# A change to a kernel

A Trainium2 kernel in raw Bass. Each change is traced through the code before it is run; then its result is given, and at the end why.

## The kernel

This version passes the check below. Parts that the changes do not touch are left out, as marked.

~~~python
from contextlib import ExitStack
import concourse.bass as bass
from concourse import mybir
F32 = mybir.dt.float32
BF16 = mybir.dt.bfloat16
F32R = mybir.dt.float32r
ALU = mybir.AluOpType
ACT = mybir.ActivationFunctionType
AX = mybir.AxisListType
P = 128
D = 256
FT = D // P
H = 16
HD = D // H
SLOT = 32
HG = H // 4
LN_EPS = 1e-5
# ... lines 18 to 22 left out
def head(i, k):
    half = P // 2
# ... lines 25 to 32 stand in the diff
    E1 = TE - P
    DL = a["wdq"].shape[0]
    NR = a["wqr"].shape[0]
# ... lines 36 to 41 stand in the diff
        def sb(name, shape, dt=F32):
            return ctx.enter_context(nc.sbuf_tensor(name, shape, dt))
        def sem(name):
# ... lines 45 to 51 stand in the diff
        ident = sb("ident", [P, P])
        ident_b = sb("ident_b", [P, P], BF16)
# ... lines 54 to 57 left out
        power = sb("power", [P, 2 * H])
# ... lines 59 to 83 left out
        ar = sb("ar", [P, 1])
        sign = sb("sign", [P, 1])
# ... lines 86 to 100 stand in the diff
        ls = sb("ls", [P, 2, 2 * H])
        rs = sb("rs", [P, 2, 2 * H])
# ... lines 103 to 111 left out
        p0 = sb("p0", [P, 4, 4, T])
        p1 = sb("p1", [P, 4, 4, T1])
# ... lines 114 to 119 stand in the diff
        mv2 = sb("mv2", [P, 2, 4, 2])
        ve2 = sb("ve2", [P, 2, 4])
        rstd2 = sb("rstd2", [P, 2, 4])
        hn2 = sb("hn2", [P, 2, 4, D])
        X = sb("X", [P, 2, 3, FT, N2])
        gsum = sb("gsum", [P, 2, FT, 2])
# ... lines 126 to 130 left out
        a2 = sb("a2", [F2, 2, N2])
        a3 = sb("a3", [F3, 2, N2])
        th = sb("th", [P, 2, N2])
        base = sb("base", [P, 2, FT, N2])
        u0 = sb("u0", [P, 2, N2])
        u1 = sb("u1", [P, 2, N2])
# ... lines 137 to 143 stand in the diff
        s_cp = sem("pool_constants")
# ... lines 145 to 151 stand in the diff
        bn_done = sem("bn_done")
        mv_ready = sem("mv_ready")
        ve_done = sem("ve_done")
        rstd_done = sem("rstd_done")
        hn_ready = sem("hn_ready")
        hnT_done = sem("hnT_transposed")
        hnT_ready = sem("hnT_ready")
        qkv_done = sem("qkv_done")
        qkv_ready = sem("qkv_ready")
# ... lines 161 to 174 left out
        mxT_ready = sem("mxT_ready")
# ... lines 176 to 191 left out
        h1_ready = sem("h1_ready")
        pool_waits = sem("pool_waits")
        dve_waits = sem("dve_waits")
# ... lines 195 to 206 left out
        def pairs(eng, body):
            if PAIRS == 1:
                body(0, False, False)
            else:
                body(0, False, True)
                if PAIRS > 2:
                    with eng.Fori(1, PAIRS - 1) as i:
                        body(i, True, True)
                body(PAIRS - 1, True, False)
        def state(cyc):
            return 2 - cyc % 2 if cyc else 0
# ... lines 218 to 225 stand in the diff
            (wqr[:], a["wqr"]), (wkr[:], a["wkr"]), (woT[:], a["woT"]),
            (cn_w1[:], a["cn_w1"].rearrange("(t p) m -> p t m", p=P)),
# ... lines 228 to 232 left out
            (cn_b4[:, 0:1], a["cn_b4"].partition_broadcast(P)),
            (gc_w1[:], a["gc_w1"].rearrange("(t p) m -> p t m", p=P)),
            (gc_w2[:], a["gc_w2"]), (gc_w3[:], a["gc_w3"]),
            (gc_b1[:], a["gc_b1"].rearrange("(p o) -> p o", o=1)),
            (gc_b2[:], a["gc_b2"].rearrange("(p o) -> p o", o=1)),
# ... lines 238 to 245 stand in the diff
            with eng.Fori(0, B // 2 - 1) as i:
                step(i * 2 + 2, 0, True, True, True)
                step(i * 2 + 3, 1, True, True, True)
            step(B, 0, False, True, True)
            step(B + 1, 1, False, False, True)
        def later(m, n):
# ... lines 252 to 279 stand in the diff
                sp.wait_ge(h1_stored[par], 16 * B + 1)
            def load2(dst, i, c, s):
                for t in range(2):
                    src = h1_dram[:, t * P:t * P + TS[t], :].rearrange("(g n) p d -> g p n d", n=2)
                    sp.dma_start(dst[0:TS[t], c, t, :, :], src[i * 2 + c]).then_inc(s[c], 16)
# ... lines 285 to 287 left out
            def store_out(i, c):
                for t in range(2):
                    sp.wait_ge(y_ready[c], i * 2 + t + 1)
                    dst = out[:, t * P:t * P + TS[t], :].rearrange("(g n) p d -> g p n d", n=2)
                    sp.dma_start(dst[i * 2 + c], hk[0:TS[t], c, t, :, :]).then_inc(out_stored[c], 16)
            def next_hl(i):
                for c in range(2):
                    sp.wait_ge(hn2_ready[c], i * 4)
                    load2(hl, i, c, hl_loaded)
            def store_and_next_hk(i):
                for c in range(2):
                    store_out(i, c)
                    sp.wait_ge(out_stored[c], i * 32 + 32)
# ... lines 301 to 310 left out
            for c in range(2):
                sp.wait_ge(out_stored[c], 32 * PAIRS)
        @block.gpsimd
        def _(pool):
            g = nc.gpsimd
            g.memset(ident[:], 0.0).then_inc(s_cp, 1)
# ... lines 317 to 319 left out
            g.memset(power[:], -0.5).then_inc(s_cp, 1)
            g.memset(rms_eps[:], RMS_EPS).then_inc(s_cp, 1)
            for par in range(2):
                g.memset(ve[:, par, :], 0.0).then_inc(h1_stored[par], 1)
# ... lines 324 to 329 left out
                            pattern=[[0, 2], [-1, E1]], channel_multiplier=1).then_inc(s_cp, 1)
            g.affine_select(out=sign[:], in_=sign[:], compare_op=ALU.is_ge, fill=-1.0, base=P // 2 - 1,
# ... lines 332 to 344 stand in the diff
                g.affine_select(out=v, in_=v, compare_op=ALU.is_ge, fill=0.0, base=0,
                                pattern=[[0, HG], [1, P]], channel_multiplier=-1).then_inc(m_done, 1)
                wait(e_done, m * 12 + 3 * i + 3)
                v = p1[:T1, i, :, :]
                g.affine_select(out=v, in_=v, compare_op=ALU.is_ge, fill=0.0, base=0,
                                pattern=[[0, HG], [1, T1]], channel_multiplier=-1).then_inc(m_done, 1)
            def residual(m, par):
# ... lines 352 to 357 stand in the diff
                     .then_inc(h1_ready, 1)
# ... lines 359 to 371 stand in the diff
                g.tensor_scalar(ve2[:, c, :], mv2[:, c, :, 1], LN_EPS, None, ALU.add).then_inc(ve2_done[c], 1)
                pool.wait_ge(ve2_done[c], i + 1)
                g.tensor_tensor(rstd2[:, c, :], ve2[:, c, :], power[:, 0:4], ALU.pow).then_inc(rstd2_done[c], 1)
            with pool.Fori(0, PAIRS) as i:
# ... lines 376 to 378 left out
        def _(act):
            s = nc.scalar
            def copy(o, i_):
                return s.activation(o, i_, ACT.Copy)
            def exps(m, i):
                for jj in range(2):
                    act.wait_ge(t_done, m * 12 + 3 * i + jj + 1)
                    s.activation(p0[:, i, 2 * jj:2 * jj + 2, :],
                                 ps[:, TT[jj], 0:2 * TE].rearrange("p (a b) -> p a b", b=TE)[:, :, 0:T],
                                 ACT.Exp).then_inc(e_done, 1)
# ... lines 389 to 399 stand in the diff
                act.wait_ge(qkv_done, m * 4 + 2 * t + f + 1)
                s.activation(sq[:M, t, :, 8 * f:8 * f + 8, :], bank[:, Q:K + 1], ACT.Square).then_inc(sq_ready, 1)
                copy(qkv[:M, par, t, :, 8 * f:8 * f + 8, 0:HD], bank).then_inc(qkv_ready, 1)
            def rms(m, t):
                M = TS[t]
# ... lines 405 to 410 left out
            def q_high_part(m, par, t):
# ... lines 412 to 414 left out
                copy(q2[:M, t, :, 0:3:2, :], x_.to_broadcast([M, H, 2, HD])).then_inc(q_high, 1)
# ... lines 416 to 424 left out
            def ctx1(m):
                act.wait_ge(pv_done, m * 2 + 2)
                copy(ctxT[:, 2:4, :], ps[:, W[0], 0:N2].rearrange("p (a b) -> p a b", b=T))\
                    .then_inc(ctx1_ready, 1)
            def step(n, par, new, old, late):
                if late:
                    ctx1(n - 2)
# ... lines 432 to 444 stand in the diff
                if new:
                    qkv_copy(n, par, 1, 0)
                if old:
                    exps(n - 1, 2)
                if new:
# ... lines 450 to 452 left out
                if old:
                    exps(n - 1, 3)
                if new:
                    q_high_part(n, par, 1)
            s.add_instruction(mybir.InstLoadActFuncSet(name=nc.get_next_instruction_name(), ins=[], outs=[],
# ... lines 458 to 463 stand in the diff
                    act.wait_ge(x_done[c], i * 2 + f + 1)
                    copy(X[:, c, 0, f, :], ps[:, 4 * c + f, 0:N2]).then_inc(x_ready[c], 1)
            def gnet(i, c, l):
                act.wait_ge(g_done[c], i * 3 + l + 1)
                if l == 0:
                    s.activation(ga1[:, c, :], ps[:G1, 4 * c + 3, 0:2], ACT.Gelu, bias=gc_b1[:, 0:1],
                                 scale=1.0 / T).then_inc(g_ready[c], 1)
# ... lines 471 to 531 left out
        @block.vector
        def _(dve):
# ... lines 534 to 540 stand in the diff
            dve.wait_ge(s_cv, 2)
# ... lines 542 to 548 stand in the diff
            v.tensor_copy(ident_b[:], ident[:]).then_inc(s_cv, 1)
            v.tensor_copy(ident_r[:], ident[:]).then_inc(s_cv, 1)
            v.tensor_copy(cn_w4r[:], cn_w4[:, 0:1].to_broadcast([F3, P]))
            v.tensor_copy(gc_w3r[:], gc_w3[:, 0:1].to_broadcast([G2, P]))
            v.tensor_scalar(cn_b4[:, 1:2], cn_b4[:, 0:1], 0.5, None, ALU.mult)
            v.tensor_scalar(gc_b3[:, 1:2], gc_b3[:, 0:1], 0.5, None, ALU.mult)
            v.tensor_scalar(c_tf[:], sign[:], ar[:, 0:1], 0.3, ALU.mult, ALU.mult).then_inc(s_cv, 1)
            v.tensor_scalar(c_gf[:], sign[:], ar[:, 0:1], 0.7, ALU.mult, ALU.mult).then_inc(s_cv, 1)
            v.tensor_scalar(c_base[:], sign[:], 0.1, None, ALU.mult).then_inc(s_cv, 1)
            dve.wait_ge(s_pw, 4)
            v.tensor_copy(small[:, Q, :], ps[:HD, 0, 0:HD]).then_inc(s_pwc, 1)
            v.tensor_copy(small[:, K, :], ps[:HD, 1, 0:HD]).then_inc(s_pwc, 1)
            v.tensor_copy(a_v[:], ps[:HD, 2, 0:HD]).then_inc(s_pwc, 1)
# ... lines 562 to 586 stand in the diff
            def rms_sum(m, t):
                M = TS[t]
                dve.wait_ge(sq_ready, m * 4 + 2 * t + 2)
                v.tensor_reduce(ss[:M, t, :], sq[:M, t].rearrange("p s h d -> p (s h) d"), AX.X, ALU.add)\
                 .then_inc(ss_ready, 1)
            def rms_mul(m, par, t):
# ... lines 593 to 599 left out
                v.tensor_tensor(y2[:M, t, :], y, y, ALU.mult).then_inc(y2_ready, 1)
                dve.wait_ge(xh_ready, n)
                dve.wait_ge(y2_ready, n)
                v.tensor_tensor(y2[:M, t, :], y2[:M, t, :], xh[:M, t, :], ALU.mult).then_inc(y2x_ready, 1)
# ... lines 604 to 609 left out
                v.tensor_tensor(qk, qk, r, ALU.mult).then_inc(qk_normed, 1)
            def k_sum(m, par, t):
# ... lines 612 to 616 left out
                v.tensor_tensor(k, k, wk, ALU.mult).then_inc(kw_done, 1)
                dve.wait_ge(kw_done, n)
                v.tensor_tensor(k, k, qkv[:M, par, t, R, :, 0:HD], ALU.add).then_inc(k_ready, 1)
# ... lines 620 to 625 left out
            def q_low_part(m, par, t):
                M = TS[t]
                dve.wait_ge(q_high, m * 2 + t + 1)
                v.tensor_tensor(q2[:M, t, :, 1, :], qkv[:M, par, t, Q, :, 0:HD], q2[:M, t, :, 0, :].bitcast(F32),
                                ALU.subtract).then_inc(q2_ready, 1)
# ... lines 631 to 639 left out
            def attend(m):
                for t in range(2):
# ... lines 642 to 646 left out
                    if isinstance(m, int):
                        dve.wait_ge(h1_ready, m * 2 + t - 1)
                    r = rden[:M, t, :].rearrange("p (h o) -> p h o", o=1).to_broadcast([M, H, HD])
                    v.tensor_tensor(att[:M, t, :].rearrange("p (h d) -> p h d", d=HD), c[:, :, 0:HD], r,
                                    ALU.mult).then_inc(att_ready, 1)
            def maxima(m, i):
                n = m * 12 + 3 * i
                dve.wait_ge(s_done, n + 1)
                v.tensor_reduce(mx[:, 0, head(i, 0)[2]:head(i, 3)[2] + 1:2], ps[:, SA, :].rearrange("p (a b) -> p a b", b=P),
                                AX.X, ALU.max, negate=True).then_inc(s_max, 1)
                for jj in range(2):
                    dve.wait_ge(s_done, n + 2 + jj)
                    v.tensor_reduce(mx[:T1, 1, head(i, 2 * jj)[2]:head(i, 2 * jj + 1)[2] + 1:2],
                                    ps[:T1, SB[jj], 0:2 * TE].rearrange("p (a b) -> p a b", b=TE),
                                    AX.X, ALU.max, negate=True).then_inc(s_max, 1)
            def step(n, par, new, old, late):
                if late:
# ... lines 664 to 689 stand in the diff
                    rms_sum(n, 1)
                if old:
                    ctx0(n - 1)
                if new:
                    rms_mul(n, par, 1)
# ... lines 695 to 700 stand in the diff
                for k in range(4):
                    t, n = divmod(k, 2)
                    v.bn_stats(st2[:TS[t], c, k, :], hl[:TS[t], c, t, n, :]).then_inc(bn2_done[c], 1)
                dve.wait_ge(bn2_done[c], i * 4 + 4).then_inc(dve_waits, 1)
                for k in range(4):
                    M = TS[k // 2]
                    v.bn_aggr(mv2[:M, c, k, :], st2[:M, c, k, :]).then_inc(mv2_ready[c], 1)
            def apply2(i, c, first):
# ... lines 709 to 711 left out
                for k in range(4):
                    t, n = divmod(k, 2)
                    M = TS[t]
                    v.tensor_scalar(hn2[:M, c, k, :], hl[:M, c, t, n, :], mv2[:M, c, k, 0:1],
                                    rstd2[:M, c, k:k + 1], ALU.subtract, ALU.mult).then_inc(hn2_ready[c], 1)
            def gsums(i, c):
                dve.wait_ge(x_ready[c], i * 2 + 2)
                v.tensor_reduce(gsum[:, c, :, :], X[:, c, 0, :, :].rearrange("p f (n t) -> p (f n) t", t=T), AX.X,
                                ALU.add).then_inc(gsum_ready[c], 1)
# ... lines 721 to 724 left out
            def update(i, c, cyc, first):
                n = i * CYCLES + cyc + 1
                old, new = X[:, c, state(cyc)], X[:, c, state(cyc + 1)]
# ... lines 728 to 791 left out
        def _(pe):
            t_ = nc.tensor
            pe.wait_ge(s_w, N_W)
            t_.matmul(ps[:HD, 0, 0:HD], wdq[:], wuqT[:], start=True, stop=True).then_inc(s_pw, 1)
            for c in range(2):
                mm = t_.matmul(ps[:HD, 1, 0:HD], wdkv[:, c, :], wukvT[:, c, 0:HD], start=c == 0, stop=c == 1)
            mm.then_inc(s_pw, 1)
            for c in range(2):
                mm = t_.matmul(ps[:HD, 2, 0:HD], wukvT[:, c, HD:2 * HD], wdkv[:, c, :], start=c == 0, stop=c == 1)
            mm.then_inc(s_pw, 1)
            t_.matmul(ps[:HD, 3, 0:HD], wkr[:], wqr[:], start=True, stop=True).then_inc(s_pw, 1)
            pe.wait_ge(s_pwc, 3)
            t_.matmul(ps[:HD, 4, 0:HD], a_v[:], woT[:], start=True, stop=True).then_inc(s_pw, 1)
# ... lines 805 to 832 stand in the diff
                again = i > 0 or later(m, 1)
                def products(b, ks, width, keys, queries):
                    M = keys.stop - keys.start
                    for x_, k in enumerate(ks):
                        rows, j, h = head(i, k)
                        t_.matmul(ps[:M, b, x_ * width:x_ * width + width], kT[rows, j, keys], qT[rows, j, queries],
                                  start=x_ == 0, stop=False)
                def less_max(b, ks, width, keys, queries):
                    M = keys.stop - keys.start
                    for x_, k in enumerate(ks):
                        rows, j, h = head(i, k)
                        mm = t_.matmul(ps[:M, b, x_ * width:x_ * width + width],
                                       ident_r[:, h:h + 1].to_broadcast([P, M]), mxT[:, queries],
                                       start=False, stop=k == ks[-1])
                    mm.then_inc(t_done, 1)
                first = [(TT[jj], (2 * jj, 2 * jj + 1), TE, slice(0, P), slice(0, TE)) for jj in range(2)]
# ... lines 849 to 853 left out
                if i == 0:
                    pe.wait_ge(mxT_ready, m + 1)
# ... lines 856 to 861 left out
            def pv(m, par, jj):
                pe.wait_ge(m_done, m * 8 + 4 * jj + 4)
                for j2 in range(2):
# ... lines 865 to 869 left out
                    for i in range(4):
                        mm = t_.matmul(ps[SLOT * i:SLOT * i + SLOT, W[1 - jj], j2 * T + P:j2 * T + T],
                                       qkv[:T1, par, 1, V, 4 * j + i, :], p1[:T1, j // 2 * 2 + i % 2, (4 * j + i) % 8 // 2, :], start=False, stop=True,
                                       tile_position=(0, SLOT * i))
                mm.then_inc(pv_done, 1)
            def qk_transpose(x2, banks, b):
                for j2 in range(2):
                    h = 2 * (2 * b + j2)
                    for t in range(2):
                        M = (P, E1)[t]
                        mm = t_.transpose(ps[:, banks[b], j2 * TE + t * P:j2 * TE + t * P + M].bitcast(F32R),
                                          x2[:M, t, h:h + 2, :, :].rearrange("p h s d -> p (h s d)"),
                                          ident_r[:M, :M])
                mm.then_inc(qk_transposed, 1)
            def ctx_transpose(m, t):
                M = TS[t]
                for j in range(4):
                    mm = t_.transpose(ps[:M, TT[t], j * P:j * P + P], ctxT[:, j, t * P:t * P + M], ident[:, :])
                mm.then_inc(ctx_transposed, 1)
            def scores(m, i):
# ... lines 890 to 892 left out
                for k in range(4):
                    rows, j, h = head(i, k)
# ... lines 895 to 898 left out
                for jj in range(2):
                    if i > 0:
                        pe.wait_ge(s_max, n - 1 + jj)
                    bank = ps[:T1, SB[jj], 0:2 * TE].rearrange("p (a b) -> p a b", b=TE)
                    for x_ in range(2):
                        rows, j, h = head(i, 2 * jj + x_)
# ... lines 905 to 921 stand in the diff
                    pv(n - 2, par, 1)
                if old:
                    if not late:
                        pe.wait_ge(qkv_ready, n * 4)
                    pe.wait_ge(q2_ready, o * 2 + 2)
                    qk_transpose(q2, QB, 0)
# ... lines 928 to 935 stand in the diff
                    ctx_transpose(n - 2, 0)
                    ctx_transpose(n - 2, 1)
                if old:
# ... lines 939 to 1000 stand in the diff
                for f in range(FT):
                    for k in range(4):
                        t, n = divmod(k, 2)
                        M = TS[t]
                        mm = t_.transpose(ps[:, 4 * c + f, n * T + t * P:n * T + t * P + M],
                                          hn2[:M, c, k, f * P:f * P + P], ident[:M, :M])
                    mm.then_inc(x_done[c], 1)
            def gnet(i, c, l):
                b = 4 * c + 3
                if l == 0:
                    pe.wait_ge(gsum_ready[c], i + 1)
                    for f in range(FT):
                        mm = t_.matmul(ps[:G1, b, 0:2], gc_w1[:, f, :], gsum[:, c, f, :], start=f == 0,
                                       stop=f == FT - 1)
                else:
                    pe.wait_ge(g_ready[c], i * 3 + l)
                    mm = t_.matmul(ps[:G2, b, 0:2], gc_w2[:], ga1[:, c, :], start=True, stop=True) if l == 1 else \
                        t_.matmul(ps[:, b, 0:2], gc_w3r[:], ga2[:, c, :], start=True, stop=True)
                mm.then_inc(g_done[c], 1)
            def layer(i, c, cyc, l, prev=True, nxt=True):
                n = (i * CYCLES + cyc) * 5
                last = cyc == CYCLES - 1
                if l == 0:
                    if last and nxt:
                        pe.wait_ge(x_ready[c], i * 2 + 4)
                    for f in range(FT):
# ... lines 1027 to 1030 left out
                        for mt in range(2):
                            mm = t_.matmul(ps[:, 4 * c + mt, 0:N2], cn_w1[:, f, mt * P:mt * P + P],
# ... lines 1033 to 1035 left out
                elif l == 1:
                    if cyc == 0 and prev:
                        pe.wait_ge(y_ready[c], i * 2)
                    for f in range(2):
                        pe.wait_ge(l_ready[c], n + f + 1)
                        mm = t_.matmul(ps[:, 4 * c + 2, 0:N2], cn_w2[:, f, :], a1[:, c, f, :], start=f == 0, stop=f == 1)
# ... lines 1042 to 1051 left out
            def y_transpose(i, c, nxt):
# ... lines 1053 to 1056 left out
                for t in range(2):
                    M = TS[t]
                    for n in range(2):
                        for f in range(FT):
                            mm = t_.transpose(ps[:M, 4 * c + 2 + t, n * D + f * P:n * D + f * P + P],
# ... lines 1062 to 1104 left out
def kernel(**inputs):
# ... lines 1106 to 1110 left out
    x = np.asarray(inputs["x"])
    B, C, Hh, Ww = x.shape
# ... lines 1113 to 1122 stand in the diff
        "wdq": lay("attn_W_DQ"), "wuqT": lay("attn_W_UQ").T,
        "wdkv": lay("attn_W_DKV").reshape(2, P, HD).transpose(1, 0, 2),
        "wukvT": lay("attn_W_UKV").T.reshape(2, P, 2 * HD).transpose(1, 0, 2),
        "wqr": lay("attn_W_QR"), "wkr": lay("attn_W_KR"), "woT": lay("attn_W_O").T,
# ... lines 1127 to 1138 left out
    shape = (B, gh * gw + 1, D)
# ... lines 1140 to 1143 left out
~~~

## The check

Each version is built for the chip and then run in the instruction-level simulator with its race detector on. The run must end, and the outputs must be finite and agree with the reference within bounds. A version can fail by a data race, a semaphore race, a deadlock, NaN or inf, wrong values, a read of memory that it has not written, or a refusal by the build. The simulator fills memory that was never written with NaN and refuses most reads of bytes that still belong to an earlier tile. The race detector takes semaphore waits and drains, with what follows from them, as order. Queue order serves between TensorE's matmuls and transposes, except in the row-tile case below; on another engine it does not order a compute instruction's write after an earlier compute instruction's read, whatever the distance. It also counts as data races, when nothing orders them, two engines on one PSUM bank and 32-partition quadrant, reads included; two matmuls from different row tiles of one tiling mode into one bank and quadrant; and two Pool instructions in which different Q7 cores both read or both write the same 16 partitions, the cores being counted from each operand's start partition. A wait on an engine's compute instruction covers its earlier compute instructions. Most reads of SBUF or PSUM bytes last written under another tensor's name are refused, padding included.

## Change 1, to the kernel above

~~~diff
--- before.py
+++ after.py
@@ -25,8 +25,10 @@
     j, g = 4 * (i // 2) + k, i % 2
     return slice(half * g, half * g + half), j, 2 * j + g
 def build(nc, a, out):
-    B, _, KT, NP = a["x"].shape
-    T = NP + 1
+    NG, _, KT, GW = a["x"].shape
+    B, T, _ = out.shape
+    NT = GW // P
+    NTILES = NG * NT
     TS = [P, T - P]
     T1 = TS[1]
     TE = T + T % 2
@@ -36,6 +38,8 @@
     F1, F2, F3 = a["cn_w1"].shape[1], a["cn_w2"].shape[1], a["cn_w3"].shape[1]
     G1, G2 = a["gc_w1"].shape[1], a["gc_w2"].shape[1]
     N2 = 2 * T
+    h_dram = nc.dram_tensor("h_scratch", (NG * GW, D), F32, kind="Internal").ap()
+    hnT_dram = nc.dram_tensor("hnT_scratch", (P, FT, NG * GW), F32, kind="Internal").ap()
     h1_dram = nc.dram_tensor("h1_scratch", (B, T, D), F32, kind="Internal").ap()
     ctx = ExitStack()
     with ctx:
@@ -45,7 +49,8 @@
             return ctx.enter_context(nc.semaphore(name))
         ps = ctx.enter_context(nc.psum_tensor("ps", [P, 8, 512], F32))
         w_tok = sb("w_tok", [P, KT, D])
-        tok_add = sb("tok_add", [P, 2, D])
+        tok_b = sb("tok_b", [P, D])
+        cls_h = sb("cls_h", [P, D])
         w_qkv = sb("w_qkv", [P, 4, 8, HD])
         wk_row = sb("wk_row", [P, HD])
         wq_row = sb("wq_row", [P, HD])
@@ -86,15 +91,13 @@
         c_tf = sb("c_tf", [P, 1])
         c_gf = sb("c_gf", [P, 1])
         c_base = sb("c_base", [P, 1])
-        xb = sb("xb", [P, 2, KT, T])
+        cls_st = sb("cls_st", [P, 6])
+        cls_mv = sb("cls_mv", [P, 2])
+        cls_r = sb("cls_r", [P, 2])
+        cls_hn = sb("cls_hn", [P, D])
+        hnT = sb("hnT", [P, 2, FT, T])
         h = sb("h", [P, 2, 2, D])
         h1 = sb("h1", [P, 2, 2, D])
-        st = sb("st", [P, 2, 6])
-        mv = sb("mv", [P, 2, 2])
-        ve = sb("ve", [P, 2, 1])
-        rstd = sb("rstd", [P, 2, 1])
-        hn = sb("hn", [P, 2, D])
-        hnT = sb("hnT", [P, FT, T])
         qkv = sb("qkv", [P, 2, 2, 4, H, SLOT])
         sq = sb("sq", [P, 2, 2, H, HD])
         ss = sb("ss", [P, 2, 2 * H])
@@ -114,6 +117,17 @@
         ctxT = sb("ctxT", [P, HG, T])
         rden = sb("rden", [P, 2, H])
         att = sb("att", [P, 2, D])
+        with ExitStack() as first:
+            def sb0(name, shape, dt=F32):
+                return first.enter_context(nc.sbuf_tensor(name, shape, dt))
+            xg = sb0("xg", [P, 2, KT, GW])
+            hg = sb0("hg", [P, 2, NT, D])
+            hnTg = sb0("hnTg", [P, 2, FT, GW])
+            st = sb0("st", [P, 2, 6])
+            mv = sb0("mv", [P, 2, 2])
+            ve = sb0("ve", [P, 2, 1])
+            rstd = sb0("rstd", [P, 2, 1])
+            hn = sb0("hn", [P, 2, D])
         hl = sb("hl", [P, 2, 2, 2, D])
         hk = sb("hk", [P, 2, 2, 2, D])
         st2 = sb("st2", [P, 2, 4, 6])
@@ -137,7 +151,7 @@
         SA, SB, TT, TK, W = 0, (1, 2), (3, 4), 5, (6, 7)
         QB = (TK, W[1], TT[0], TT[1])
         KB = (SB[0], SB[1], W[0], TK)
-        TOK = (SA, W[0])
+        TOK, TOKT = (0, 1), (2, 3)
         WQ = ((W[0], W[1]), (W[1], W[0]))
         s_w = sem("weights_loaded")
         s_blk = sem("qkv_blocks_loaded")
@@ -145,7 +159,14 @@
         s_cv = sem("dve_constants")
         s_pw = sem("weight_products_ready")
         s_pwc = sem("weight_products_copied")
-        x_loaded = [sem("x_loaded0"), sem("x_loaded1")]
+        xg_loaded = [sem("xg_loaded0"), sem("xg_loaded1")]
+        hg_stored = [sem("hg_stored0"), sem("hg_stored1")]
+        hnTg_stored = [sem("hnTg_stored0"), sem("hnTg_stored1")]
+        hnT_loaded = [sem("hnT_loaded0"), sem("hnT_loaded1")]
+        h_loaded = [sem("h_loaded0"), sem("h_loaded1")]
+        s_cls = sem("cls_rows_loaded")
+        cls_bn, cls_mv_ready, cls_ve, cls_rstd = sem("cls_bn"), sem("cls_mv"), sem("cls_ve"), sem("cls_rstd")
+        cls_hn_ready, cls_T, cls_ready = sem("cls_hn"), sem("cls_transposed"), sem("cls_ready")
         h1_stored = [sem("h1_stored0"), sem("h1_stored1")]
         tok_done = sem("tok_done")
         h_ready = sem("h_ready")
@@ -218,8 +239,8 @@
         block = ctx.enter_context(nc.Block())
         small_w = [
             (w_tok[:], a["w_tok"]),
-            (tok_add[:, 0, :], a["tok_b"].partition_broadcast(P)),
-            (tok_add[:, 1, :], a["tok_b"].partition_broadcast(P)),
+            (tok_b[:], a["tok_b"].partition_broadcast(P)),
+            (cls_h[:], a["cls"].partition_broadcast(P)),
             (wk_row[:], a["wk"].partition_broadcast(P)),
             (wq_row[:], a["wq"].partition_broadcast(P)),
             (wdq[:], a["wdq"]), (wuqT[:], a["wuqT"]), (wdkv[:], a["wdkv"]), (wukvT[:], a["wukvT"]),
@@ -238,8 +259,13 @@
             (gc_b3[:, 0:1], a["gc_b3"].partition_broadcast(P)),
             (ar[:], a["ar"].partition_broadcast(P)),
         ]
-        N_CV = 15
-        N_W = 16 * (len(small_w) + 1)
+        N_CV = 14
+        N_W = 16 * len(small_w)
+        def groups(eng, body):
+            body(0, 0, 0)
+            with eng.Fori(0, (NG - 1) // 2) as i:
+                body(i * 2 + 1, 1, i)
+                body(i * 2 + 2, 0, i + 1)
         def images(eng, step):
             step(0, 0, True, False, False)
             step(1, 1, True, True, False)
@@ -252,28 +278,63 @@
             return not isinstance(m, int) or m >= n
         @block.sync
         def _(sp):
-            for dst, src in small_w:
-                sp.dma_start(dst, src).then_inc(s_w, 16)
-            sp.wait_ge(s_w, N_W - 16)
-            sp.dma_start(tok_add[0:1, 0, :], a["cls"]).then_inc(s_w, 16)
-            def load_x(m, par):
-                sp.dma_start(xb[:, par, :, 1:T], a["x"][m]).then_inc(x_loaded[par], 16)
+            def load_xg(g, par):
+                sp.dma_start(xg[:, par, :, :], a["x"][g]).then_inc(xg_loaded[par], 16)
+            def store_hg(g, par):
+                sp.wait_ge(h_ready, g * NT + NT)
+                sp.dma_start(h_dram.rearrange("(g t p) d -> g p t d", p=P, t=NT)[g], hg[:, par, :, :])\
+                  .then_inc(hg_stored[par], 16)
+            def store_hnTg(g, par):
+                sp.wait_ge(hnT_ready, g * NT + NT)
+                sp.dma_start(hnT_dram.rearrange("p f (g n) -> g p f n", n=GW)[g], hnTg[:, par, :, :])\
+                  .then_inc(hnTg_stored[par], 16)
+            def load_image(m, par):
+                sp.dma_start(hnT[:, par, :, 1:T], hnT_dram.rearrange("p f (m n) -> m p f n", n=T - 1)[m])\
+                  .then_inc(hnT_loaded[par], 16)
+                rows = h_dram.rearrange("(m n) d -> m n d", n=T - 1)[m]
+                sp.dma_start(h[1:P, par, 0, :], rows[0:P - 1, :]).then_inc(h_loaded[par], 16)
+                sp.dma_start(h[0:T1, par, 1, :], rows[P - 1:T - 1, :]).then_inc(h_loaded[par], 16)
             def store_h1(m, par):
                 sp.wait_ge(h1_ready, m * 2 + 1)
                 sp.dma_start(h1_dram[m, 0:P, :], h1[:, par, 0, :]).then_inc(h1_stored[par], 16)
                 sp.wait_ge(h1_ready, m * 2 + 2)
                 sp.dma_start(h1_dram[m, P:T, :], h1[0:T1, par, 1, :]).then_inc(h1_stored[par], 16)
-            load_x(0, 0)
-            load_x(1, 1)
+            load_xg(0, 0)
+            for dst, src in small_w:
+                sp.dma_start(dst, src).then_inc(s_w, 16)
+            load_xg(1, 1)
+            for par in range(2):
+                sp.dma_start(h[0:1, par, 0, :], a["cls"]).then_inc(s_cls, 16)
             sp.wait_ge(s_cv, 1)
             sp.wait_ge(s_pwc, 5)
             for n in range(8):
                 sp.dma_start(w_qkv[HD * n:HD * n + HD, :, n, :], small[:, :, :]).then_inc(s_blk, 16)
+            def group(g, par, first, more):
+                if not first:
+                    store_hnTg(g - 1, 1 - par)
+                store_hg(g, par)
+                if more:
+                    sp.wait_ge(tok_done, g * NT + NT)
+                    load_xg(g + 2, par)
+            group(0, 0, True, True)
+            with sp.Fori(0, (NG - 3) // 2) as i:
+                group(i * 2 + 1, 1, False, True)
+                group(i * 2 + 2, 0, False, True)
+            group(NG - 2, 1, False, False)
+            sp.wait_ge(hnTg_stored[0], 16)
+            sp.wait_ge(hg_stored[0], 16)
+            for m in range(2):
+                load_image(m, m)
+            group(NG - 1, 0, False, False)
+            store_hnTg(NG - 1, 0)
+            for par in range(2):
+                sp.wait_ge(hnTg_stored[par], 16 * ((NG + 1 - par) // 2))
+                sp.wait_ge(hg_stored[par], 16 * ((NG + 1 - par) // 2))
             with sp.Fori(0, B // 2 - 1) as i:
                 for par in range(2):
-                    sp.wait_ge(tok_done, i * 4 + 2 * par + 2)
-                    load_x(i * 2 + 2 + par, par)
                     store_h1(i * 2 + par, par)
+                    sp.wait_ge(qkv_done, i * 8 + 4 * par + 4)
+                    load_image(i * 2 + 2 + par, par)
             store_h1(B - 2, 0)
             store_h1(B - 1, 1)
             for par in range(2):
@@ -332,13 +393,14 @@
                             pattern=[[0, 1]], channel_multiplier=-1).then_inc(s_cp, 1)
             def wait(semaphore, value):
                 pool.wait_ge(semaphore, value).then_inc(pool_waits, 1)
-            def norm(m, t):
-                M = TS[t]
-                n = m * 2 + t + 1
-                wait(mv_ready, n)
-                g.tensor_scalar(ve[:M, t, :], mv[:M, t, 1:2], LN_EPS, None, ALU.add).then_inc(ve_done, 1)
-                pool.wait_ge(ve_done, n)
-                g.tensor_tensor(rstd[:M, t, :], ve[:M, t, :], power[:M, 0:1], ALU.pow).then_inc(rstd_done, 1)
+            def norm(n, k):
+                wait(mv_ready, n + 1)
+                g.tensor_scalar(ve[:, k, :], mv[:, k, 1:2], LN_EPS, None, ALU.add).then_inc(ve_done, 1)
+                pool.wait_ge(ve_done, n + 1)
+                g.tensor_tensor(rstd[:, k, :], ve[:, k, :], power[:, 0:1], ALU.pow).then_inc(rstd_done, 1)
+            def group(g_, par, k):
+                for t in range(NT):
+                    norm(g_ * NT + t, t % 2)
             def select(m, i):
                 wait(e_done, m * 12 + 3 * i + 2)
                 v = p0[:, i, :, 0:P]
@@ -352,6 +414,8 @@
                 for t in range(2):
                     M = TS[t]
                     pool.wait_ge(att_ready, m * 2 + t + 1)
+                    if t == 0:
+                        wait(h_loaded[par], m * 16 + 32 - 16 * par)
                     if later(m, 2):
                         pool.wait_ge(h1_stored[par], m * 16 - 16 * par + 1)
                     g.tensor_tensor(h1[:M, par, t, :], h[:M, par, t, :], att[:M, t, :], ALU.add)\
@@ -359,13 +423,16 @@
             def step(n, par, new, old, late):
                 if late:
                     residual(n - 2, par)
-                if new:
-                    norm(n, 0)
-                    norm(n, 1)
                 if old:
                     for i in range(4):
                         select(n - 1, i)
             pool.wait_ge(s_w, N_W)
+            pool.wait_ge(cls_mv_ready, 1)
+            g.tensor_scalar(cls_r[:, 0:1], cls_mv[:, 1:2], LN_EPS, None, ALU.add).then_inc(cls_ve, 1)
+            pool.wait_ge(cls_ve, 1)
+            g.tensor_tensor(cls_r[:, 1:2], cls_r[:, 0:1], power[:, 0:1], ALU.pow).then_inc(cls_rstd, 1)
+            pool.wait_ge(s_cls, 32)
+            groups(pool, group)
             images(pool, step)
             def norm2(i, c):
                 wait(mv2_ready[c], i * 4 + 4)
@@ -389,11 +456,13 @@
                 act.wait_ge(t_done, m * 12 + 3 * i + 3)
                 s.activation(p1[:T1, i, :, :], ps[:T1, TK, 0:4 * E1].rearrange("p (a b) -> p a b", b=E1)[:, :, 0:T1],
                              ACT.Exp).then_inc(e_done, 1)
-            def hnT_copy(m, t):
-                act.wait_ge(hnT_done, m * 2 + t + 1)
-                a, b = t * P, t * P + TS[t]
-                copy(hnT[:, :, a:b], ps[:, W[1 - t], 0:N2].rearrange("p (f n) -> p f n", f=FT)[:, :, a:b])\
-                    .then_inc(hnT_ready, 1)
+            def group(g, par, k):
+                for t in range(NT):
+                    act.wait_ge(hnT_done, g * NT + t + 1)
+                    if t == 0 and later(k, 1):
+                        act.wait_ge(hnTg_stored[par], k * 16)
+                    copy(hnTg[:, par, :, t * P:t * P + P],
+                         ps[:, TOKT[t % 2], 0:FT * P].rearrange("p (f n) -> p f n", f=FT)).then_inc(hnT_ready, 1)
             def qkv_copy(m, par, t, f):
                 M = TS[t]
                 bank = ps[:M, WQ[t][f], :].rearrange("p (s h d) -> p s h d", s=4, d=HD)
@@ -432,13 +501,11 @@
                 if old:
                     qkT_copy(n - 1)
                 if new:
-                    hnT_copy(n, 0)
                     qkv_copy(n, par, 0, 0)
                     qkv_copy(n, par, 0, 1)
                 if old:
                     exps(n - 1, 0)
                 if new:
-                    hnT_copy(n, 1)
                     rms(n, 0)
                 if old:
                     exps(n - 1, 1)
@@ -458,6 +525,11 @@
                                                        engine=s.engine, act_func_set_id=LN_EXP_SET))
             act.wait_ge(s_cv, N_CV)
             act.wait_ge(s_cp, 10)
+            act.wait_ge(cls_T, 1)
+            for par in range(2):
+                copy(hnT[:, par, :, 0:1],
+                     ps[:, TOKT[1], 0:FT * P].rearrange("p (f n) -> p f n", f=FT)[:, :, 0:1]).then_inc(cls_ready, 1)
+            groups(act, group)
             images(act, step)
             def x_copy(i, c):
                 for f in range(FT):
@@ -534,7 +606,6 @@
             v = nc.vector
             v.memset(w_qkv[:], 0.0).then_inc(s_cv, 1)
             v.memset(qkv[:], 0.0).then_inc(s_cv, 1)
-            v.memset(xb[:, :, :, 0:1], 0.0).then_inc(s_cv, 1)
             v.memset(mxT[:].bitcast(F32), 0.0).then_inc(s_cv, 1)
             v.memset(q2[:].bitcast(F32), 0.0).then_inc(s_cv, 1)
             v.memset(k2[:].bitcast(F32), 0.0).then_inc(s_cv, 1)
@@ -542,7 +613,7 @@
             v.memset(qkv[:, :, :, V, :, HD:HD + 1].rearrange("p a t h o -> p (a t) h o"), 1.0).then_inc(s_cv, 1)
             dve.wait_ge(s_w, N_W)
             v.tensor_scalar(wq_row[:], wq_row[:], float(HD) ** -0.5, None, ALU.mult).then_inc(s_cv, 1)
-            dve.wait_ge(s_cv, 8)
+            dve.wait_ge(s_cv, 7)
             v.tensor_tensor(wk_row[:], wk_row[:], wq_row[:], ALU.mult).then_inc(s_cv, 1)
             dve.wait_ge(s_cp, 10)
             v.memset(mv2[:], 1.0).then_inc(s_cv, 1)
@@ -562,25 +633,31 @@
             v.tensor_tensor(small[:, R, :], ps[:HD, 3, 0:HD], wq_row[:HD, :], ALU.mult).then_inc(s_pwc, 1)
             dve.wait_ge(s_pw, 5)
             v.tensor_copy(small[:, V, :], ps[:HD, 4, 0:HD]).then_inc(s_pwc, 1)
-            def embed(m, par, t):
-                M = TS[t]
-                dve.wait_ge(tok_done, m * 2 + t + 1)
-                if later(m, 2):
-                    dve.wait_ge(h1_ready, m * 2 + t - 3)
-                v.tensor_tensor(h[:M, par, t, :], ps[:M, TOK[t], 0:D], tok_add[:M, t, :], ALU.add)\
-                 .then_inc(h_ready, 1)
-            def stats(m, par, t):
-                M = TS[t]
-                n = m * 2 + t + 1
-                dve.wait_ge(h_ready, n)
-                v.bn_stats(st[:M, t, :], h[:M, par, t, :]).then_inc(bn_done, 1)
-                dve.wait_ge(bn_done, n).then_inc(dve_waits, 1)
-                v.bn_aggr(mv[:M, t, :], st[:M, t, :]).then_inc(mv_ready, 1)
-            def hn_apply(m, par, t):
-                M = TS[t]
-                dve.wait_ge(rstd_done, m * 2 + t + 1)
-                v.tensor_scalar(hn[:M, t, :], h[:M, par, t, :], mv[:M, t, 0:1], rstd[:M, t, :],
+            def embed(n, par, t):
+                dve.wait_ge(tok_done, n + 1)
+                v.tensor_tensor(hg[:, par, t, :], ps[:, TOK[t % 2], 0:D], tok_b[:], ALU.add).then_inc(h_ready, 1)
+            def stats(n, par, t):
+                dve.wait_ge(h_ready, n + 1)
+                v.bn_stats(st[:, t % 2, :], hg[:, par, t, :]).then_inc(bn_done, 1)
+                dve.wait_ge(bn_done, n + 1).then_inc(dve_waits, 1)
+                v.bn_aggr(mv[:, t % 2, :], st[:, t % 2, :]).then_inc(mv_ready, 1)
+            def hn_apply(n, par, t):
+                dve.wait_ge(rstd_done, n + 1)
+                if later(n, 2):
+                    dve.wait_ge(hnT_done, n - 1)
+                v.tensor_scalar(hn[:, t % 2, :], hg[:, par, t, :], mv[:, t % 2, 0:1], rstd[:, t % 2, :],
                                 ALU.subtract, ALU.mult).then_inc(hn_ready, 1)
+            def group(g, par, k):
+                for t in range(NT):
+                    n = g * NT + t
+                    if t == 0 and later(k, 1):
+                        dve.wait_ge(hg_stored[par], k * 16)
+                    embed(n, par, t)
+                    stats(n, par, t)
+                    if t:
+                        hn_apply(n - 1, par, t - 1)
+                    elif later(g, 1):
+                        hn_apply(n - 1, 1 - par, NT - 1)
             def mxT_copy(m):
                 dve.wait_ge(mx_transposed, m + 1)
                 v.tensor_copy(mxT[:H, 0:T], ps[:H, SA, 0:T]).then_inc(mxT_ready, 1)
@@ -664,26 +741,11 @@
                     attend(n - 2)
                 if old:
                     kT_copy(n - 1)
-                if new:
-                    embed(n, par, 0)
-                    stats(n, par, 0)
-                if old:
-                    maxima(n - 1, 0)
-                if new:
-                    hn_apply(n, par, 0)
-                if old:
-                    maxima(n - 1, 1)
-                if new:
-                    embed(n, par, 1)
-                if old:
-                    maxima(n - 1, 2)
-                    maxima(n - 1, 3)
-                if new:
-                    stats(n, par, 1)
-                if old:
+                if old:
+                    for i in range(4):
+                        maxima(n - 1, i)
                     mxT_copy(n - 1)
                 if new:
-                    hn_apply(n, par, 1)
                     rms_sum(n, 0)
                     rms_mul(n, par, 0)
                     k_sum(n, par, 0)
@@ -695,6 +757,15 @@
                     k_sum(n, par, 1)
                     q_low_part(n, par, 0)
                     q_low_part(n, par, 1)
+            dve.wait_ge(s_w, N_W)
+            v.bn_stats(cls_st[:], cls_h[:]).then_inc(cls_bn, 1)
+            dve.wait_ge(cls_bn, 1)
+            v.bn_aggr(cls_mv[:], cls_st[:]).then_inc(cls_mv_ready, 1)
+            dve.wait_ge(cls_rstd, 1)
+            v.tensor_scalar(cls_hn[:], cls_h[:], cls_mv[:, 0:1], cls_r[:, 1:2], ALU.subtract, ALU.mult)\
+             .then_inc(cls_hn_ready, 1)
+            groups(dve, group)
+            hn_apply(NTILES - 1, 0, NT - 1)
             images(dve, step)
             def stats2(i, c):
                 dve.wait_ge(hl_loaded[c], i * 32 + 32)
@@ -805,28 +876,35 @@
             pe.wait_ge(s_cv, N_CV)
             pe.wait_ge(s_pwc, 5)
             pe.wait_ge(s_cp, 10)
-            def tok(m, par, t, ks=None):
-                M = TS[t]
-                for k in range(KT) if ks is None else ks:
-                    mm = t_.matmul(ps[:M, TOK[t], 0:D], xb[:, par, k, t * P:t * P + M], w_tok[:, k, :],
+            def tok(par, t):
+                for k in range(KT):
+                    mm = t_.matmul(ps[:, TOK[t % 2], 0:D], xg[:, par, k, t * P:t * P + P], w_tok[:, k, :],
                                    start=k == 0, stop=k == KT - 1)
-                if ks is None or KT - 1 in ks:
-                    mm.then_inc(tok_done, 1)
+                mm.then_inc(tok_done, 1)
+            def hn_transpose(n, t):
+                pe.wait_ge(hn_ready, n + 1)
+                if later(n, 2):
+                    pe.wait_ge(hnT_ready, n - 1)
+                for f in range(FT):
+                    mm = t_.transpose(ps[:, TOKT[t % 2], f * P:f * P + P], hn[:, t % 2, f * P:f * P + P], ident[:, :])
+                mm.then_inc(hnT_done, 1)
+            def group(g, par, k):
+                pe.wait_ge(xg_loaded[par], k * 16 + 16)
+                for t in range(NT):
+                    n = g * NT + t
+                    if later(g, 1) or t >= 2:
+                        pe.wait_ge(h_ready, n - 1)
+                    tok(par, t)
+                    if later(g, 1) or t >= 2:
+                        hn_transpose(n - 2, t)
             def mx_transpose(m):
                 for t in range(2):
                     M = TS[t]
                     mm = t_.transpose(ps[:H, SA, t * P:t * P + M], mx[:M, t, :], ident[:M, :M])
                 mm.then_inc(mx_transposed, 1)
-            def hn_transpose(m, t):
+            def project(m, par, t, f):
                 M = TS[t]
-                pe.wait_ge(hn_ready, m * 2 + t + 1)
-                for f in range(FT):
-                    mm = t_.transpose(ps[:, W[1 - t], f * T + t * P:f * T + t * P + M],
-                                      hn[:M, t, f * P:f * P + P], ident[:M, :M])
-                mm.then_inc(hnT_done, 1)
-            def project(m, t, f):
-                M = TS[t]
-                t_.matmul(ps[:M, WQ[t][f], :], hnT[:, f, t * P:t * P + M],
+                t_.matmul(ps[:M, WQ[t][f], :], hnT[:, par, f, t * P:t * P + M],
                           w_qkv[:].rearrange("p s h d -> p (s h d)"), start=True, stop=True).then_inc(qkv_done, 1)
             def scoresT(m, i):
                 n = m * 12 + 3 * i
@@ -905,17 +983,8 @@
                         t_.matmul(bank[:, x_, :], qT[rows, j, P:T], kT[rows, j, :], start=x_ == 0, stop=False)
                     t_.matmul(bank[:, :, P:TE], ident_b[:T1, :T1], mask1[:T1], start=False, stop=True)\
                       .then_inc(s_done, 1)
-            cuts = (0, 3, 3, 4, 5, KT)
-            TOK0 = [range(x, y) for x, y in zip(cuts, cuts[1:])]
             def step(n, par, new, old, late):
                 o, opar = n - 1, 1 - par
-                if new:
-                    pe.wait_ge(x_loaded[par], n * 8 + 16 - 8 * par)
-                    if later(n, 1):
-                        pe.wait_ge(h_ready, n * 2 - 1)
-                    if late:
-                        pe.wait_ge(mxT_ready, n - 1)
-                    tok(n, par, 0, TOK0[0])
                 if late:
                     if old:
                         pe.wait_ge(qkv_ready, n * 4)
@@ -928,8 +997,6 @@
                     if late:
                         pe.wait_ge(ctx0_ready, n - 1)
                     qk_transpose(q2, QB, 1)
-                if new:
-                    tok(n, par, 0, TOK0[1])
                 if late:
                     pe.wait_ge(ctx0_ready, n - 1)
                     pe.wait_ge(ctx1_ready, n - 1)
@@ -939,62 +1006,50 @@
                     pe.wait_ge(k2_ready, o * 2 + 2)
                     qk_transpose(k2, KB, 0)
                     qk_transpose(k2, KB, 1)
-                if new:
-                    tok(n, par, 0, TOK0[2])
-                if old:
                     if late:
                         pe.wait_ge(att_ready, o * 2)
                     qk_transpose(q2, QB, 2)
                     qk_transpose(q2, QB, 3)
-                if new:
-                    tok(n, par, 0, TOK0[3])
-                if old:
                     pe.wait_ge(qT_ready, o * 4 + 1)
                     qk_transpose(k2, KB, 2)
                     qk_transpose(k2, KB, 3)
-                if new:
-                    tok(n, par, 0, TOK0[4])
-                if old:
                     pe.wait_ge(qT_ready, o * 4 + 4)
                     pe.wait_ge(kT_ready, o * 4 + 4)
-                for i in range(4):
-                    if new and i < 3:
-                        tok(n, par, 1, range(i * KT // 3, (i + 1) * KT // 3))
-                    if new and i == 0:
-                        pe.wait_ge(h_ready, n * 2 + 1)
-                    if new and i == 3:
-                        hn_transpose(n, 0)
-                    if old:
+                    for i in range(4):
                         scores(o, i)
                 if new:
                     if not old:
                         pe.wait_ge(s_blk, 128)
-                    pe.wait_ge(h_ready, n * 2 + 2)
-                    pe.wait_ge(hnT_ready, n * 2 + 1)
-                    project(n, 0, 0)
-                    project(n, 0, 1)
+                    pe.wait_ge(hnT_loaded[par], n * 8 + 16 - 8 * par)
+                    project(n, par, 0, 0)
+                    project(n, par, 0, 1)
                 if old:
                     pe.wait_ge(s_max, o * 12 + 12)
                     mx_transpose(o)
                     scoresT(o, 0)
-                if new:
-                    pe.wait_ge(qkv_ready, n * 4 + 1)
-                    hn_transpose(n, 1)
-                if old:
                     scoresT(o, 1)
                 if new:
-                    pe.wait_ge(hnT_ready, n * 2 + 2)
                     pe.wait_ge(qkv_ready, n * 4 + 2)
-                    project(n, 1, 0)
+                    project(n, par, 1, 0)
                 if old:
                     scoresT(o, 2)
                 if new:
-                    project(n, 1, 1)
+                    project(n, par, 1, 1)
                 if old:
                     if new:
                         pe.wait_ge(qkv_ready, n * 4 + 3)
                     pv(o, opar, 0)
                     scoresT(o, 3)
+            pe.wait_ge(cls_hn_ready, 1)
+            for f in range(FT):
+                mm = t_.transpose(ps[:, TOKT[1], f * P:f * P + P], cls_hn[:, f * P:f * P + P], ident[:, :])
+            mm.then_inc(cls_T, 1)
+            pe.wait_ge(cls_ready, 2)
+            groups(pe, group)
+            for t in (2, 3):
+                hn_transpose(NTILES - 4 + t, t)
+            pe.wait_ge(h_ready, NTILES)
+            pe.wait_ge(hnT_ready, NTILES)
             images(pe, step)
             def x_transpose(i, c):
                 pe.wait_ge(hn2_ready[c], i * 4 + 4)
@@ -1113,10 +1168,11 @@
     S = 16
     gh, gw = Hh // S, Ww // S
     KT = C * S * S // P
-    patches = x.reshape(B, C, gh, S, gw, S).transpose(0, 1, 3, 5, 2, 4).reshape(B, KT, P, gh * gw)
+    GW = 4 * P
+    patches = x.reshape(B, C, gh, S, gw, S).transpose(1, 3, 5, 0, 2, 4).reshape(KT, P, -1, GW)
     w = lay("tok_W")
     arrays = {
-        "x": patches.transpose(0, 2, 1, 3),
+        "x": patches.transpose(2, 1, 0, 3),
         "cls": np.asarray(inputs["cls_tok"]).reshape(1, D),
         "w_tok": w.T.reshape(KT, P, D).transpose(1, 0, 2),
         "tok_b": lay("tok_b"),
~~~

### Trace

Step 1. Hunks in diff order.
- `build` head: shapes now come from `NG`, `GW = 512` and `out.shape`; `NT = 4`, `NTILES = NG*NT`.
- New DRAM scratch `h_dram` and `hnT_dram`.
- `tok_add` becomes `tok_b` and `cls_h`.
- `xb` and the old `st..hn` go; the `cls_*` tiles arrive, and `hnT` gains a parity.
- `with ExitStack() as first:` scopes `xg, hg, hnTg, st, mv, ve, rstd, hn`; it closes before `hl`, `hk`, `st2`, `mv2` and so on are allocated.
- PSUM: `TOK = (0,1)`, `TOKT = (2,3)`.
- New semaphores for groups and the class row.
- `small_w` list, `N_CV = 14`, `N_W`, and the `groups` helper.
- SP: group loads, group stores and per-image loads.
- Pool: `norm` per tile, an `h_loaded` wait in `residual`, a class-row preamble.
- ACT: `group` copies to `hnTg`; class column into `hnT`.
- DVE: `xb` memset removed, `wait_ge(s_cv, 7)`, `embed/stats/hn_apply` per tile.
- PE: `tok`, `hn_transpose`, `group`; token pieces leave `step`.
- Host: `patches` regrouped in 512 columns.

Step 2. Semaphore counts on constants. The removed `xb` memset carried one `s_cv`, and both `N_CV` 15→14 and the wait 8→7 drop by one. `N_W = 16 * len(small_w)` matches the dropped extra class DMA. These agree.

Step 3. `groups` on PE, first trips. Group 0, par 0: `xg_loaded[0] >= 16`. Tiles 0 and 1 run freely; tile 2 waits `h_ready >= 1`, tile 3 waits `h_ready >= 2`, which is the bank user two tiles back. Then `hn_transpose(0)` waits `hn_ready >= 1`. On DVE, `hn_apply(0)` comes after `embed(1)` and `stats(1)`, which need only `tok_done >= 2`. No cycle appears. Does the tail agree? The tail transposes tiles NTILES-2 and NTILES-1, and DVE adds `hn_apply(NTILES - 1, 0, 3)`. The tile count closes for odd `NG`; the dimension that fixes `NG` is not printed (B=128 with 196 patches would give 49).

Step 4. SP loop. `group(0)` waits `h_ready >= 4`, stores, waits `tok_done >= 4`, loads group 2. The loop loads up to group `NG-1`, and `group(NG-2)` and `group(NG-1)` load nothing. Buffer reuse: `embed` at t=0 waits `hg_stored[par] >= 16k`, the ACT copy waits `hnTg_stored[par] >= 16k`, and the reload of `xg` waits `tok_done`. Images 0 and 1 are loaded after group 0's stores: for 196 patches the two take 392 columns, below 512, and both `hnTg_stored[0]` and `hg_stored[0]` are waited. These are ordered by `sp.wait_ge(hnTg_stored[0], 16)` and its neighbour.

Step 5. Image phase. `load_image(i*2+2+par, par)` follows `store_h1`, which waits for `h1_ready` (Pool has then read `h`), and `qkv_done >= 8i+4par+4` (PE has then read `hnT`). Pool's wait `h_loaded[par] >= m*16 + 32 - 16*par` is 32 for m=0, 32 for m=1 and 64 for m=2: two DMAs per image, full counts. Column 0 of `hnT` is ACT's, once, and the loads write only `1:T`. Row 0 of `h` is awaited by `pool.wait_ge(s_cls, 32)`. Nothing is open here.

Step 6. Reused bytes. `first` is closed before `hl`, so its space is free for the tensors that follow; that is the hunk's purpose. What are the offsets from the start of the freed space? The old token cuts end `(…, 4, 5, KT)`, and `KT = C*S*S//P = 6` for three channels. `xg` is 2*6*512*4 = 24576 bytes, parity 0 at 0..12287, parity 1 at 12288..24575. Then come `hg` 8192, `hnTg` 8192, small ones and `hn` 2048.
The later tensors, as printed in order: `hl` 2*2*2*256*4 = 8192, `hk` 8192, `st2` 2*4*6*4 = 192, so `mv2` begins at 16576 and takes 64 bytes. That lies inside `xg` parity 1, k = (16576-12288)//2048 = 2. Rounding of allocations by a few tens of bytes does not move it out.

Step 7. Who writes `mv2` early? An unchanged line near the edited DVE preamble does: `v.memset(mv2[:], 1.0).then_inc(s_cv, 1)`, behind `dve.wait_ge(s_w, N_W)`, `dve.wait_ge(s_cv, 7)` and `dve.wait_ge(s_cp, 10)`. In the earlier version `mv2` had bytes of its own from the start, so an early memset was harmless; now those bytes are `xg` during the token phase.

Step 8. Is that memset ordered with the DMA that fills `xg` parity 1? SP issues `load_xg(0, 0)`, then all of `small_w`, then `load_xg(1, 1)`, with no wait in front. `load_xg(1, 1)` increments `xg_loaded[1]`. DVE's waits cover `s_w`, which counts only the `small_w` transfers; `s_cp` is Pool's; `s_cv` is its own. Nothing printed on DVE waits on `xg_loaded[1]` before the memset, and SP's first wait on `s_cv` (`sp.wait_ge(s_cv, 1)`) stands after the load is issued. So neither side waits for the other. The Trainium skill's DMA page says issue on one queue does not order completions, and that only the full completion semaphore of that transfer tells its data has landed; the `small_w` counts say nothing of `load_xg(1, 1)`. Two unordered writes, DVE and DMA, hit the same 64 bytes in 128 partitions. This is a data race on every schedule, since no wait can give an order.

Step 9. Could a left-out line close it? The gap lines 542–548 stand in the diff, and they show the memset still there with only these waits. The gap at lines 59–83 lies before the scoped block and does not shift relative offsets.

Step 10. A second consequence. `mv2` rows from T1 up are never written for t=1, since `bn_aggr` writes `mv2[:M, c, k, :]`, while `norm2` reads all partitions through `mv2[:, c, :, 1]`. After the token phase those rows hold `xg` bytes, so that read would be refused. It comes much later than the race. If the memset landed after the DMA, PE's read of `xg` k=2 for group 1 would also meet `mv2`'s name, also after the second of the two writes.

Step 11. Remaining places briefly. The `ve` memset by Pool writes `ve` under its own name, allocated in the scoped block. PSUM hand-over to the images waits `h_ready >= NTILES` and `hnT_ready >= NTILES`. For the class row, PE's transpose into bank 3 is followed by `pe.wait_ge(cls_ready, 2)` before the groups. These hold. Space falls within the reused area, with no sign of overflow.

Step 12. Weighing. The scheme of group stores and image loads is sound, but the initial `mv2` memset now writes into the live `xg` parity 1 buffer, unordered with `load_xg(1, 1)`. That conflict comes at the very start on every schedule, ahead of the stale read in `norm2`. The forecast is a data race.

Verdict before the run: it fails with a data race (chance of passing: 6 in 100).

### Result

The version failed with a data race.

~~~text
RaceCondition: Single-core race (core 0)
WRITE(mv2) without proper synchronization with prior op WRITE(xg) that updates xg_loaded1 to 16, but this WRITE only waited on xg_loaded1 >= 0. The prior op is SDMA packets on HWDGE queue of SP (qSPDynamicHW) engines 0,1,2,3,4,5,6,7,8,9,10,11,12,13,14,15 (#28 on engine 0).
Prior Instruction I-80 :  SP DMACopy out=[dt.float32@xg_set+3072:[[6144, 128], [1, 3072]]] in=[dt.float32@in_x_set+393216:[[3072, 128], [1, 3072]]] queue=qSPDynamicHW mode=Copy oob_is_err=True cce_op=AluOpType.bypass single_packet=False ant_dge_precooked=True  update:S[xg_loaded1]+=16
Current Instruction I-1505 : DVE Memset wait:S[pool_constants]>=10 out=[dt.float32@mv2_set:[[16, 128], [1, 16]]] mode=Const constant=1065353216  update:S[dve_constants]++1
~~~

## Trying a fix

Steps 6 to 8 found it: the DVE Memset of `mv2` (I-1505, waiting only on `pool_constants`) meets the `xg` load I-80, which raises `xg_loaded1` to 16. `mv2` needs bytes outside `first`; a later memset would also change `N_CV`.

~~~diff
--- before.py
+++ after.py
@@ -118,4 +118,5 @@
         rden = sb("rden", [P, 2, H])
         att = sb("att", [P, 2, D])
+        mv2 = sb("mv2", [P, 2, 4, 2])
         with ExitStack() as first:
             def sb0(name, shape, dt=F32):
@@ -132,5 +133,4 @@
         hk = sb("hk", [P, 2, 2, 2, D])
         st2 = sb("st2", [P, 2, 4, 6])
-        mv2 = sb("mv2", [P, 2, 4, 2])
         ve2 = sb("ve2", [P, 2, 4])
         rstd2 = sb("rstd2", [P, 2, 4])
~~~

Allocated before `first` opens, `mv2` shares no byte with `xg`, so the early memset is harmless and `norm2` still finds 1.0 in the rows that `bn_aggr` leaves alone. All counts stay. The 64 bytes move from after the scoped block to before it, and the later tensors reach past that block anyway, so the peak hardly moves. The remaining risk is another early write in a left-out line, or an order that the removed token waits used to give the image phase. Chance of passing: 73 in 100.

The patched version passed the check.

The run confirms that `mv2` with bytes of its own ends the race, and that its new place brings no other fault in the simulator; the patched version was not run on a chip. The patch cures the fault. It adds no wait and gives up only the reuse of 64 bytes per partition. "waiting only on `pool_constants`" holds for the instruction's own wait: DVE had already passed `dve.wait_ge(s_w, N_W)` and `dve.wait_ge(s_cv, 7)`.

## Why change 1 failed

The rule that decides the case comes from the stated check: an engine's access and a DMA's access to the same bytes, at least one of them a write, need an order made by semaphore waits or drains, or by what follows from them. The Trainium skill's page "DMA: Bandwidth & Descriptors" adds that only the full completion increment shows that data has landed. Before the change `mv2` shared no bytes with a live buffer.

On a chip, a memset that lands after the load would put 1.0 into sixteen columns of `xg` at k=2, for group 1's first tile, and wrong token embeddings would follow.

The trace in hindsight. Step 7 decided it, by asking who writes `mv2` early; steps 6 and 8 supplied the offset and the missing wait. The figures 16576, k=2 and 64 bytes recount correctly, and the 3072 elements of one parity in the message confirm `KT` = 6, which step 6 took for three channels.

Step 10 is false in "never written for t=1": the memset writes every row of `mv2`. The `xg` loads would then cover those rows, so its refused read stays likely but was not run. The patched version does not have that fault, since `mv2` keeps its own bytes.

Step 11 is false in "Space falls within the reused area". `hl`, `hk`, `st2`, `mv2` and `hn2` take 24832 bytes, and `X`, `base`, `th`, `u0`, `u1`, `a2` and `a3` take 104 bytes for each of the `N2` columns. Since `T` is above 128, that is more than the roughly 43100 bytes of the scoped block, so the later tensors run past its end. They still fit in SBUF, as the patched run shows.

Steps 3 and 4 used 196 patches and B=128, which the printed code does not fix. The failing run settles the overlap and the missing order only. The later group and image waits are borne out by the patched version, which differs only in where `mv2` is declared.

To carry over. When a scoped allocation is closed so that later tensors reuse its bytes, check that each access to those later tensors, even an unchanged early memset, is ordered after the last accesses to the scoped buffers on the same bytes, by transfers and engines alike. An early write that is merely ordered before them is no race, but its values are lost once the scoped buffer is filled.
